# A change to a kernel

A Trainium2 kernel in raw Bass. Each change is traced through the code before it is run; then its result is given, and at the end why.

## The inputs

From the reference program:

~~~python
kernel_name = 'mk_xattn_ffn_d2_seqx_r4_27e445'
~~~

The reference program's inputs, by name, type and shape:

~~~text
x: float32 [4, 512, 256]
ctx_1024: float32 [4, 1601, 256]
mask_Bx1xSxS2_ik1: int32 [4, 1, 512, 1601]
L0_xattn_Wq: float32 [256, 256]
L0_xattn_bq: float32 [256]
L0_xattn_Wk: float32 [256, 256]
L0_xattn_bk: float32 [256]
L0_xattn_Wv: float32 [256, 256]
L0_xattn_bv: float32 [256]
L0_ffn_w_q: float32 [256, 512]
L0_ffn_w_k: float32 [256, 512]
L0_ffn_w_gate: float32 [256, 64]
L0_ffn_value_experts: float32 [8, 8, 256, 64]
L0_ffn_output_experts: float32 [8, 8, 64, 256]
L1_xattn_wq_w: float32 [256, 256]
L1_xattn_wq_b: float32 [256]
L1_xattn_wk_w: float32 [256, 256]
L1_xattn_wk_b: float32 [256]
L1_xattn_wv_w: float32 [256, 256]
L1_xattn_wv_b: float32 [256]
L1_xattn_fo_w: float32 [256, 256]
L1_xattn_fo_b: float32 [256]
L1_ffn_gate_weight: float32 [32, 256]
L1_ffn_gate_up_proj: float32 [32, 384, 256]
L1_ffn_down_proj: float32 [32, 256, 192]
~~~

## The kernel

This version passes the check below. Parts that the changes do not touch are left out, as marked.

~~~python
from contextlib import ExitStack, contextmanager
import numpy as np
import concourse.bass as bass
from concourse import mybir
ALU = mybir.AluOpType
ACT = mybir.ActivationFunctionType
AX_X = mybir.AxisListType.X
F32 = mybir.dt.float32
BF16 = mybir.dt.bfloat16
I32 = mybir.dt.int32
P = 128
NB, S, D = 4, 512, 256
SK = 1601
NT = S // P
NC = D // P
NKT = -(-SK // P)
KW = [min(P, SK - P * i) for i in range(NKT)]
BANK = 512
NKC = -(-SK // BANK)
KC = [min(BANK, SK - BANK * i) for i in range(NKC)]
# ... lines 21 to 25 left out
HC, DC = 16, 16
SCALE_C = float(D) ** -0.5
NG, GH = 4, 4
NS = 3
VW = 32
TERMS = [(0, 0), (0, 1), (0, 2), (1, 0), (1, 1), (2, 0)]
KROWS = len(TERMS) * DC
MASKED = -1e20
ED, KD = 32, 8
# ... lines 35 to 38 left out
class Build:
# ... lines 40 to 42 left out
    def sb(self, ctx, name, shape, dt=F32):
        return ctx.enter_context(self.nc.sbuf_tensor(name, shape, dt))
    def sem(self, name):
        s = self.ctx.enter_context(self.nc.semaphore(name))
        self.sems.append(s)
        return s
    @contextmanager
    def semaphores(self):
        self.sems = []
        with ExitStack() as self.ctx:
            yield
            numbers = sorted(s.num for s in self.sems)
            self.nc.sync.sem_clear(range(numbers[0], numbers[-1] + 1))
            self.nc.all_engine_barrier()
# ... lines 57 to 66 left out
def norm_vector(v, k, n, x, xn):
# ... lines 68 to 78 left out
def norm_scalar(act, k, n):
    act.wait_ge(n.aggr, NT)
    k.nc.scalar.activation(k.std[:, :], k.mv[:, :, 1], ACT.Sqrt, bias=k.eps[:, 0:1]).then_inc(n.std, 1)
def norm_tensor(pe, k, n, xn):
    for t in range(NT):
        pe.wait_ge(n.normed, t + 1)
        for c in range(NC):
            mm = pe.transpose(k.ps[:, c, t * P:(t + 1) * P], xn[:, t, c * P:(c + 1) * P], k.ident[:, :])
    mm.then_inc(n.turned, 1)
def turned_scalar(act, k, n, xT):
    act.wait_ge(n.turned, 1)
    k.nc.scalar.copy(xT[:, 0, :], k.ps[:, 0, :]).then_inc(n.xT_a, 1)
def turned_vector(v, k, n, xT):
    v.wait_ge(n.turned, 1)
    v.tensor_copy(xT[:, 1, :], k.ps[:, 1, :]).then_inc(n.xT_v, 1)
def turned_wait(eng, n):
    eng.wait_ge(n.xT_a, 1)
    eng.wait_ge(n.xT_v, 1)
def setup(k, A):
# ... lines 98 to 100 left out
    with ExitStack() as own:
        zeros = k.sb(own, "zeros", [P, NSLOT * D // P // ZFILL])
        block = own.enter_context(nc.Block())
        @block.gpsimd
        def _(g):
# ... lines 106 to 125 left out
        def _(v):
            v.memset(k.eps[:, :], EPS).then_inc(eps_done, 1)
            for e in range(EB):
                v.memset(k.desc[:, e:e + 1], float(EB - e)).then_inc(eps_done, 1)
            v.memset(k.gp[:, :, :], 0.0).then_inc(eps_done, 1)
            for i in range(KD):
                v.memset(k.number[:, i:i + 1], float(i + 1)).then_inc(eps_done, 1)
            for e in range(ED):
                v.memset(k.base[:, e:e + 1], float(CAP * e - NSLOT)).then_inc(eps_done, 1)
            v.memset(k.carry[:, :], 0.0).then_inc(eps_done, 1)
            v.memset(zeros[:, :], 0.0).then_inc(zeros_done, 1)
        @block.sync
        def _(sp):
            sp.wait_ge(zeros_done, 1)
            for i in range(ZFILL):
                sp.dma_start(k.table_in.rearrange("(i p r) d -> i p (r d)", i=ZFILL, p=P)[i], zeros[:, :]).then_inc(k.zeroed, 16)
            sp.wait_ge(k.zeroed, 16 * ZFILL)
            n = 0
            for dst, src in k.weights(A):
                sp.dma_start(dst, src).then_inc(loaded, 16)
                n += 1
            sp.wait_ge(loaded, 16 * n)
def attention_a(k, A, b):
    k.ld_vx, k.ld_ox = k.sem("ld_vx"), k.sem("ld_ox")
    nc, ps = k.nc, k.ps
# ... lines 151 to 156 left out
    with ExitStack() as own:
# ... lines 158 to 163 left out
        prob = k.sb(own, "a_prob", [P, 2, SK])
        pT = k.sb(own, "a_pT", [P, NKT, P])
        oT = k.sb(own, "a_oT", [P, NC, P])
        xb = k.sb(own, "a_xb", [P, NT, D])
        ctxT = k.sb(own, "a_ctxT", [P, NC, SK])
        block = own.enter_context(nc.Block())
        @block.sync
        def _(sp):
# ... lines 172 to 184 left out
        def _(g):
            g.wait_ge(ld_x, 16)
            g.tensor_tensor(xb[:, :, :], k.x[:, :, :], k.bvA[:, :].unsqueeze(1).to_broadcast([P, NT, D]),
                            ALU.add).then_inc(xb_done, 1)
        @block.tensor
        def _(pe):
# ... lines 191 to 208 left out
            def scores(t):
                if t == 0:
                    pe.wait_ge(qk_ev, NC)
                    pe.wait_ge(ld_ctxT, 16)
                else:
                    pe.wait_ge(exped, t)
                for i in range(NKC):
                    for c in range(NC):
                        mm = pe.matmul(ps[:, i, 0:KC[i]], qk[:, c, t * P:(t + 1) * P],
                                       ctxT[:, c, i * BANK:i * BANK + KC[i]], start=c == 0, stop=c == NC - 1)
                mm.then_inc(s_mm, 1)
# ... lines 220 to 261 left out
        def _(act):
            norm_scalar(act, k, n)
            turned_scalar(act, k, n, k.xT)
            for m in range(NC):
                act.wait_ge(q_mm, m + 1)
                nc.scalar.activation(qT[:, m, :], ps[:, 2 + m, :], ACT.Identity,
                                     bias=k.bqA[:, m:m + 1]).then_inc(q_ev, 1)
            for i in range(NT + 1):
# ... lines 270 to 276 left out
                if i >= 1:
                    t = i - 1
                    for g in (1, 3):
                        act.wait_ge(turned, NKC * t + g + 1)
                        w = min(4, NKT - 4 * g)
                        rows = P if w == 4 else KW[-1]
# ... lines 283 to 287 left out
        def _(v):
# ... lines 289 to 323 left out
def attention_b(k, A, b):
    nc, ps = k.nc, k.ps
    n = NormSems(k, "nb")
    (qk_mm, q_ev, k_ev, g_mm, g_exp, g_one, g_sig, g_top, g_eq, g_key, g_first, g_pick, g_gm, val_mm, val_mul,
     val_sum, val_two, s_mm, top, exped, rinv, gp_done, turned, g_turned, ev_a, ev_v, pv_mm, o_ev, sel_mm, out_mm, x_done, zero_q, split) = (
# ... lines 329 to 332 left out
    SC = [(1, 384), (2, 0), (1, 0), (0, 0)]
# ... lines 334 to 337 left out
    with ExitStack() as own:
# ... lines 339 to 348 left out
        prob = k.sb(own, "b_prob", [P, 2, 10 * P])
        pT = k.sb(own, "b_pT", [P, 10 * P])
        oT = k.sb(own, "b_oT", [P, S])
# ... lines 352 to 355 left out
        block = own.enter_context(nc.Block())
        @block.gpsimd
        def _(g):
            g.memset(qz[:, :, :], 0.0).then_inc(zero_q, 1)
            for u in range(HB * NT):
                h, t = u // NT, u % NT
                g.wait_ge(val_sum, u + 1)
                g.tensor_copy(val[:, t, h, 1, :], val[:, t, h, 0, :]).then_inc(val_two, 1)
        @block.tensor
        def _(pe):
# ... lines 366 to 389 left out
            def scores(h):
# ... lines 391 to 394 left out
                for o, t in enumerate(ORDER):
                    if h >= 1:
                        pe.wait_ge(exped, NT * (h - 1) + DONE[o])
                    bank, off = SC[t]
# ... lines 399 to 427 left out
            def values(h):
# ... lines 429 to 460 left out
        def _(act):
# ... lines 462 to 471 left out
            def probabilities(h):
                for o, t in enumerate(ORDER):
# ... lines 474 to 476 left out
                    bank, off = SC[t]
# ... lines 478 to 486 left out
            for h in range(HB):
# ... lines 488 to 493 left out
                nc.scalar.copy(oT[:, :], ps[:, 5, :]).then_inc(o_ev, 1)
        @block.vector
        def _(v):
            norm_vector(v, k, n, k.x, k.xn)
            turned_vector(v, k, n, k.xT)
            for m in range(HB // 2):
                v.wait_ge(qk_mm, 2 * m + 2)
                v.tensor_copy(kT[:, m, :], ps[:, 4 + m % 2, :]).then_inc(k_ev, 1)
            v.wait_ge(g_exp, 1)
            v.tensor_scalar(gate[:, 1, :], gate[:, 0, :], 1.0, None, ALU.add).then_inc(g_one, 1)
# ... lines 504 to 510 left out
            v.tensor_tensor(g8[0], g8[2], gtop[:, 0, :].unsqueeze(2).to_broadcast(wide), ALU.is_equal).then_inc(g_eq, 1)
            v.wait_ge(g_eq, 1)
            v.tensor_tensor(g8[1], g8[0], k.desc[:, :].unsqueeze(1).to_broadcast(wide), ALU.mult).then_inc(g_key, 1)
# ... lines 514 to 516 left out
            v.tensor_tensor(g8[0], g8[1], gtop[:, 1, :].unsqueeze(2).to_broadcast(wide), ALU.is_equal).then_inc(g_pick, 1)
            v.wait_ge(g_pick, 1)
            gma = gm[:, :, :, :].rearrange("p t h e -> p (t h) e")
            v.tensor_tensor(gma, g8[0], g8[2], ALU.mult).then_inc(g_gm, 1)
            v.wait_ge(g_gm, 1)
            for u in range(HB * NT):
# ... lines 523 to 526 left out
                v.tensor_tensor(tmp[:, u % 2, :].rearrange("p (e d) -> p e d", e=EB),
                                ps[:, u % 2, :].rearrange("p (e d) -> p e d", e=EB),
                                gm[:, t, h, :].unsqueeze(2).to_broadcast([P, EB, DB]), ALU.mult).then_inc(val_mul, 1)
                v.wait_ge(val_mul, u + 1)
                v.tensor_reduce(val[:, t, h, 0, :], tmp[:, u % 2, :].rearrange("p (e d) -> p d e", e=EB), AX_X,
                                ALU.add).then_inc(val_sum, 1)
            def maxima(h):
                for o, t in enumerate(ORDER):
                    v.wait_ge(s_mm, NT * h + DONE[o])
                    bank, off = SC[t]
                    v.tensor_reduce(mx[:, h, t:t + 1], ps[:, bank, off:off + (t + 1) * P], AX_X, ALU.max,
                                    negate=True).then_inc(top, 1)
            def split_gates(h):
# ... lines 540 to 543 left out
                v.tensor_tensor(gr[:, 0, :, :], gm[:, :, h, :], ri[:, h, :].unsqueeze(2).to_broadcast([P, NT, EB]),
                                ALU.mult).then_inc(gs, 1)
# ... lines 546 to 557 left out
            for h in range(HB):
# ... lines 559 to 564 left out
                v.tensor_copy(gT[:, :], ps[:, 4, 0:BANK // 2].bitcast(BF16)).then_inc(ev_v, 1)
# ... lines 566 to 568 left out
                for j in range(NJ):
                    v.wait_ge(sel_mm, NJ * h + j + 1)
                    v.tensor_tensor(og[:, h % 2, j, :], oT[:, :], ps[:, 3 + j % 2, :], ALU.mult).then_inc(ev_v, 1)
            v.wait_ge(out_mm, HB)
            for t in range(NT):
                v.tensor_tensor(k.x[:, t, :], k.x[:, t, :], ps[:, 6 + t // 2, (t % 2) * D:(t % 2 + 1) * D],
                                ALU.add).then_inc(x_done, 1)
def split3(v, sem, at, f, parts, rest):
    v.tensor_copy(parts[0], f).then_inc(sem, 1)
    v.wait_ge(sem, at + 1)
    v.tensor_tensor(rest, f, parts[0], ALU.subtract).then_inc(sem, 1)
    v.wait_ge(sem, at + 2)
    v.tensor_copy(parts[1], rest).then_inc(sem, 1)
# ... lines 582 to 698 stand in the diff
     o_nat, o_turned, oT_a, oT_v, f_mm, f_ev, xb_done, saved, ones) = (
        k.sem("d_" + x) for x in (
            "ld_m", "mx_mm", "mx_v", "neg", "split_m", "m_turned", "m_row", "s_mm", "exp", "pv_mm",
            "acc_ev", "acc_turned", "o_rec", "o_nat", "o_turned", "oT_a", "oT_v", "f_mm", "f_ev", "xb", "saved", "ones"))
    NU = NT * GH * NKC
    with ExitStack() as own:
        kS = k.sb(own, "kS", [P, NS, GH, SK + SK % 2], BF16)
        qS = k.sb(own, "qS", [P, NS, GH, S], BF16)
        mp = k.sb(own, "d_mp", [P, NT, GH, NKC])
        m1 = k.sb(own, "d_m1", [P, 2, NT * GH])
        m3 = k.sb(own, "d_m3", [P, NT, 3, GH], BF16)
        mrow = k.sb(own, "d_mrow", [3 * GH, S], BF16)
        prob = k.sb(own, "d_prob", [P, 2, GH, S])
        acc = k.sb(own, "d_acc", [P, S])
        rec = k.sb(own, "d_rec", [P, NT, GH])
# ... lines 714 to 740 stand in the diff
        @block.gpsimd
        def _(g):
            for i in range(NS):
                g.memset(kS[KROWS:KROWS + 3, i, :, :].rearrange("p h s -> p (h s)").bitcast(F32), TWO_ONES).then_inc(ones, 1)
# ... lines 745 to 750 stand in the diff
                t, h, i = u // (GH * NKC), u // NKC % GH, u % NKC
                n = NU * g + u
                if u == 0:
                    pe.wait_ge(ld_q[g % NS], 16 * len(TERMS) * (g // NS + 1))
                    pe.wait_ge(ld_k[g % NS], 16 * len(TERMS) * (g // NS + 1))
                if n >= 2:
                    pe.wait_ge(mx_v, n - 1)
                pe.matmul(ps[:, 5 + n % 2, 0:KC[i]], qS[0:KROWS, g % NS, h, t * P:(t + 1) * P],
                          kS[0:KROWS, g % NS, h, i * BANK:i * BANK + KC[i]], start=True, stop=True).then_inc(mx_mm, 1)
            def turn_maxima(g):
                pe.wait_ge(split_m, 4 * (g + 1))
                if g >= 2:
                    pe.wait_ge(o_nat, g - 1)
                for t in range(NT):
# ... lines 765 to 772 stand in the diff
                if g + i >= 1:
# ... lines 774 to 791 stand in the diff
                pe.wait_ge(m_row, min(g + 2, NG))
                if g >= 1:
                    pe.wait_ge(o_nat, g)
# ... lines 795 to 820 stand in the diff
                    pe.wait_ge(exped, 2 * NKT * NG)
                    pe.wait_ge(o_nat, NG)
                for c in range(NC):
                    mm = pe.transpose(ps[:, c, t * P:(t + 1) * P], oN[:, t, c * P:(c + 1) * P], k.ident[:, :])
            mm.then_inc(o_turned, 1)
            pe.wait_ge(oT_a, 1)
            pe.wait_ge(oT_v, 1)
            for t in range(NT):
                if t >= 2:
                    pe.wait_ge(f_ev, t - 1)
                for c in range(NC):
                    mm = pe.matmul(ps[:, 2 + t % 2, 0:D], oT[:, c, t * P:(t + 1) * P], k.woC[:, c, :],
                                   start=c == 0, stop=c == NC - 1)
# ... lines 834 to 839 stand in the diff
                    for a in range(2):
                        act.wait_ge(s_mm, 2 * (NKT * g + i) + a + 1)
                        if NKT * g + i >= 2:
                            act.wait_ge(pv_mm, NKT * g + i - 1)
                        nc.scalar.activation(prob[0:w, i % 2, 2 * a:2 * a + 2, :], ps[0:w, 2 * a:2 * a + 2, :],
                                             ACT.Exp, scale=SCALE_C).then_inc(exped, 1)
                act.wait_ge(pv_mm, NKT * (g + 1))
                if g >= 1:
                    act.wait_ge(acc_turned, g)
                nc.scalar.copy(acc[:, :], ps[:, 4, :]).then_inc(acc_ev, 1)
            act.wait_ge(o_turned, 1)
            nc.scalar.copy(oT[:, 0, :], ps[:, 0, :]).then_inc(oT_a, 1)
        @block.vector
        def _(v):
            def maxima(g):
                for u in range(NU):
                    t, h, i = u // (GH * NKC), u // NKC % GH, u % NKC
# ... lines 857 to 863 stand in the diff
                    v.wait_ge(split_m, 4 * g)
                v.tensor_reduce(m1[:, 0, :], mp[:, :, :, :].rearrange("p t h i -> p (t h) i"), AX_X, ALU.max,
                                negate=True).then_inc(neg, 1)
                v.wait_ge(neg, g + 1)
                if g >= 1:
                    v.wait_ge(m_turned, g)
                f = [m1[:, i, :].rearrange("p (t h) -> p t h", t=NT) for i in range(2)]
                split3(v, split_m, 4 * g, f[0], [m3[:, :, i, :] for i in range(3)], f[1])
# ... lines 872 to 874 left out
                v.tensor_copy(mrow[:, :], ps[0:3 * GH, 7, 0:BANK // 2].bitcast(BF16)).then_inc(m_row, 1)
            def outputs(g):
                v.wait_ge(acc_turned, g + 1)
                o = ps[:, 7, :].rearrange("p (t h c) -> p t h c", t=NT, h=GH)
                v.reciprocal(rec[:, :, :], o[:, :, :, DC]).then_inc(o_rec, 1)
                v.wait_ge(o_rec, g + 1)
# ... lines 881 to 886 stand in the diff
                    outputs(g - 1)
                if g + 1 < NG:
                    maxima(g + 1)
            outputs(NG - 1)
            v.wait_ge(o_turned, 1)
            v.tensor_copy(oT[:, 1, :], ps[:, 1, :]).then_inc(oT_v, 1)
            v.wait_ge(xb_done, 1)
            for t in range(NT):
                v.wait_ge(f_mm, t + 1)
                v.tensor_tensor(k.x[:, t, :], ps[:, 2 + t % 2, 0:D], xb[:, t, :], ALU.add).then_inc(f_ev, 1)
def route(k, A, b):
    nc, ps = k.nc, k.ps
    n = NormSems(k, "nd")
    (l_mm, l_top, l_sub, exped, top8, out8, picked, den, rden, weight, step, counted, slotted, saved) = (
        k.sem("r_" + x) for x in (
            "l_mm", "l_top", "l_sub", "exp", "top8", "out8", "picked", "den", "rden", "weight", "step", "counted",
            "slotted", "saved"))
    with ExitStack() as own:
# ... lines 905 to 908 left out
        rest = k.sb(own, "r_rest", [P, NT, ED])
# ... lines 910 to 922 left out
        block = own.enter_context(nc.Block())
        @block.tensor
        def _(pe):
            norm_tensor(pe, k, n, k.xn)
            turned_wait(pe, n)
# ... lines 928 to 941 left out
        def _(act):
            norm_scalar(act, k, n)
            turned_scalar(act, k, n, k.xT)
            act.wait_ge(l_sub, 1)
            nc.scalar.activation(e[:, :, :], logit[:, :, :], ACT.Exp).then_inc(exped, 1)
        @block.vector
        def _(v):
# ... lines 949 to 959 left out
            for t in range(NT):
                v.wait_ge(top8, t + 1)
                v.match_replace(rest[:, t, :], best[:, t, :], e[:, t, :], -1.0).then_inc(out8, 1)
            v.wait_ge(out8, NT)
            v.tensor_scalar(sel[:, :, :], rest[:, :, :], 0.0, None, ALU.is_lt).then_inc(picked, 1)
            v.tensor_scalar(selb[:, :, :], rest[:, :, :], 0.0, None, ALU.is_lt).then_inc(picked, 1)
            v.tensor_reduce(dn[:, 0, :], best[:, :, :], AX_X, ALU.add).then_inc(den, 1)
# ... lines 967 to 969 left out
            v.tensor_tensor(w[:, :, :], e[:, :, :], dn[:, 1, :].unsqueeze(2).to_broadcast(wide), ALU.mult).then_inc(weight, 1)
            v.wait_ge(picked, 1)
            a, z, s, m = sel, c0, 1, 0
            while s < ED:
                v.tensor_tensor(z[:, :, s:], a[:, :, s:], a[:, :, 0:ED - s], ALU.add).then_inc(step, 1)
# ... lines 975 to 978 left out
            v.tensor_tensor(z[:, :, :], a[:, :, :], sel[:, :, :], ALU.mult).then_inc(step, 1)
            v.wait_ge(step, m + 1)
            four = [P, NT, KD, ED]
            v.tensor_tensor(hot[:, :, :, :], z[:, :, :].unsqueeze(2).to_broadcast(four),
                            k.number[:, :].unsqueeze(1).unsqueeze(3).to_broadcast(four), ALU.is_equal).then_inc(step, 1)
            v.wait_ge(counted, 1)
            pps = ps[:, 3, 0:NT * ED].rearrange("p (t e) -> p t e", e=ED)
            v.tensor_tensor(pos[:, :, :], pps, k.carry[:, :].unsqueeze(1).to_broadcast(wide), ALU.add).then_inc(step, 1)
            v.wait_ge(step, m + 3)
            v.tensor_tensor(k.carry[:, :], k.carry[:, :], ps[:, 3, NT * ED:(NT + 1) * ED], ALU.add).then_inc(step, 1)
# ... lines 989 to 1008 left out
        def _(g):
            g.wait_ge(slotted, 1)
            g.wait_ge(k.zeroed, 16 * ZFILL)
            for t in range(NT):
                for i in range(KD):
                    j = t * KD + i
                    g.indirect_dma_start(out=k.table_in[:, :], out_offset=bass.IndirectOffsetOnAxis(
                        ap=slot[:, j:j + 1], axis=0), in_=k.xn[:, t, :], in_offset=None,
                        bounds_check=NSLOT - 1, oob_is_err=False).then_inc(k.scattered, 16)
            g.wait_ge(k.scattered, (b + 1) * (16 * NT * KD))
        @block.sync
        def _(sp):
            sp.wait_ge(slotted, 2)
            sp.dma_start(k.slots[bass.ds(b, 1)].rearrange("a p j -> p (a j)"), slot[:, :]).then_inc(saved, 16)
            sp.dma_start(k.choice_w[bass.ds(b, 1)].rearrange("a p j -> p (a j)"), wk[:, :]).then_inc(saved, 16)
            sp.wait_ge(saved, 32)
def experts(k, A):
    nc, ps = k.nc, k.ps
# ... lines 1027 to 1029 left out
    stored = [k.sem(f"e_stored{i}") for i in range(2)]
    FH = FD // 2
    with ExitStack() as own:
# ... lines 1033 to 1040 left out
        block = own.enter_context(nc.Block())
        @block.sync
        def _(sp):
            for e in range(ED):
                if e >= 3:
                    sp.wait_ge(d_mm, e - 2)
                i = e % 3
                sp.dma_start(buf[:, i], k.table_in[e * CAP:(e + 1) * CAP].rearrange("(s p) d -> p s d", p=P)).then_inc(ld[i], 16)
                sp.dma_start(up[:, i], A["D_up"][e].rearrange("(c p) f -> p c f", p=P)).then_inc(ld[i], 16)
                sp.dma_start(down[:, i], A["D_down"][e].rearrange("(j f) d -> f j d", f=FH)).then_inc(ld[i], 16)
        @block.tensor
        def _(pe):
# ... lines 1053 to 1088 left out
        def _(act):
# ... lines 1090 to 1113 left out
        def _(v):
            v.memset(zrow[:, :], 0.0).then_inc(zero_row, 1)
            def read_out(e):
                v.wait_ge(d_mm, e + 1)
                if e >= 2:
                    v.wait_ge(stored[e % 2], 16 * (e // 2))
                v.tensor_copy(o[:, e % 2].rearrange("p s d -> p (s d)"), ps[:, 6 + e % 2, :]).then_inc(o_ev, 1)
            for e in range(ED):
# ... lines 1122 to 1125 left out
                v.tensor_tensor(hT[:, e % 2].rearrange("p c s -> p (c s)"), sg[:, e % 2].rearrange("p c s -> p (c s)"),
                                ps[0:FH, 4 + e % 2, :], ALU.mult).then_inc(h_done, 1)
# ... lines 1128 to 1130 left out
def combine(k, out):
    nc = k.nc
    NTT = NB * NT
    ld_x = [k.sem(f"g_x{i}") for i in range(2)]
    stored = [k.sem(f"g_out{i}") for i in range(2)]
    ld_w, acc = k.sem("g_ld_w"), k.sem("g_acc")
    with ExitStack() as own:
        slot = k.sb(own, "g_slot", [P, NB, NT * KD], I32)
        wk = k.sb(own, "g_wk", [P, NB, NT * KD])
        rows = k.sb(own, "g_rows", [P, 2, KD, D])
        x = k.sb(own, "g_x", [P, 2, D])
        block = own.enter_context(nc.Block())
# ... lines 1143 to 1145 left out
        def _(sp):
            sp.dma_start(slot[:, :, :], k.slots.rearrange("b p j -> p b j")).then_inc(ld_w, 16)
            sp.dma_start(wk[:, :, :], k.choice_w.rearrange("b p j -> p b j")).then_inc(ld_w, 16)
            for t in range(NTT + 1):
                if t < NTT:
                    if t >= 2:
                        sp.wait_ge(stored[t % 2], 16 * (t // 2))
                    sp.dma_start(x[:, t % 2, :], xt[t]).then_inc(ld_x[t % 2], 16)
                if t >= 1:
                    sp.wait_ge(acc, KD * t)
                    sp.dma_start(ot[t - 1], x[:, (t - 1) % 2, :]).then_inc(stored[(t - 1) % 2], 16)
            for i in range(2):
                sp.wait_ge(stored[i], 16 * (NTT // 2))
        @block.gpsimd
        def _(g):
            g.wait_ge(ld_w, 32)
            for t in range(NTT):
                if t >= 2:
                    g.wait_ge(acc, KD * (t - 1))
                for i in range(KD):
                    j = (t % NT) * KD + i
                    g.indirect_dma_start(out=rows[:, t % 2, i, :], out_offset=None, in_=k.table_out[:, :],
                                         in_offset=bass.IndirectOffsetOnAxis(ap=slot[:, t // NT, j:j + 1], axis=0),
                                         bounds_check=NSLOT, oob_is_err=False).then_inc(k.gathered[t % 2], 16)
        @block.vector
        def _(v):
            v.wait_ge(ld_w, 32)
            for t in range(NTT):
                v.wait_ge(ld_x[t % 2], 16 * (t // 2 + 1))
                v.wait_ge(k.gathered[t % 2], 16 * KD * (t // 2 + 1))
                for i in range(KD):
                    j = (t % NT) * KD + i
                    if i:
                        v.wait_ge(acc, KD * t + i)
                    v.scalar_tensor_tensor(out=x[:, t % 2, :], in0=rows[:, t % 2, i, :], scalar=wk[:, t // NT, j:j + 1],
                                           in1=x[:, t % 2, :], op0=ALU.mult, op1=ALU.add).then_inc(acc, 1)
class Row(Build):
    def __init__(self, nc, ctx):
        super().__init__(nc, ctx)
        def sb(name, shape, dt=F32):
            return self.sb(ctx, name, shape, dt)
        def dram(name, shape, dt):
            return nc.dram_tensor(name, shape, dt, kind="Internal").ap()
        self.ps = ctx.enter_context(nc.psum_tensor("ps", [P, 8, BANK], F32))
        self.ident = sb("ident", [P, P])
        self.identb = sb("identb", [P, P], BF16)
# ... lines 1192 to 1199 left out
        self.x = sb("x", [P, NT, D])
        self.xn = sb("xn", [P, NT, D])
        self.xT = sb("xT", [P, NC, S])
        self.gp = sb("gp", [P, NT, P], BF16)
        self.wqA, self.wkTA, self.wvA = (sb(x, [P, NC, D]) for x in ("wqA", "wkTA", "wvA"))
        self.bqA, self.bkA, self.bqC, self.bkC = (sb(x, [P, NC]) for x in ("bqA", "bkA", "bqC", "bkC"))
        self.bvA, self.bvC, self.boC = (sb(x, [P, D]) for x in ("bvA", "bvC", "boC"))
        self.wqB, self.wkB = (sb(x, [P, NC, HB * DB]) for x in ("wqB", "wkB"))
# ... lines 1208 to 1214 stand in the diff
        self.slots = dram("slots", [NB, P, NT * KD], I32)
        self.choice_w = dram("choice_w", [NB, P, NT * KD], F32)
        self.onesb = sb("onesb", [P, P], BF16)
        self.before = sb("before", [P, P], BF16)
        self.number = sb("number", [P, KD])
        self.base = sb("base", [P, ED])
        self.carry = sb("carry", [P, ED])
        self.wgD = sb("wgD", [P, NC, ED])
        self.zeroed = ctx.enter_context(nc.semaphore("zeroed"))
        self.scattered = ctx.enter_context(nc.semaphore("scattered"))
        self.gathered = [ctx.enter_context(nc.semaphore(f"gathered{i}")) for i in range(2)]
    def weights(self, A):
        for dst, src in ((self.wqA, "A_wq"), (self.wkTA, "A_wkT"), (self.wvA, "A_wv"), (self.wqB, "B_wq"),
                         (self.wkB, "B_wk"), (self.wgB, "B_wg"), (self.wqC, "C_wq"), (self.wkC, "C_wk"),
                         (self.wvC, "C_wv"), (self.woC, "C_wo"), (self.wgD, "D_wg")):
            yield dst[:, :, :], A[src].rearrange("(c p) n -> p c n", p=P)
        for dst, src in ((self.bqA, "A_bq"), (self.bkA, "A_bk"), (self.bqC, "C_bq"), (self.bkC, "C_bk")):
            yield dst[:, :], A[src]
        for dst, src in ((self.bvA, "A_bv"), (self.bvC, "C_bv"), (self.boC, "C_bo")):
            yield dst[:, :], A[src].partition_broadcast(P)
def program(nc, A, out):
    with ExitStack() as whole:
# ... lines 1237 to 1242 stand in the diff
                k.oxB = k.sb(second, "oxB", [P, HB, NJ, D])
# ... lines 1244 to 1255 stand in the diff
            combine(k, out)
def layouts(i):
    import numpy as _np
    c = _np.ascontiguousarray
    vx, ox = _np.asarray(i["L0_ffn_value_experts"]), _np.asarray(i["L0_ffn_output_experts"])
    ctx, mask = _np.asarray(i["ctx_1024"]), _np.asarray(i["mask_Bx1xSxS2_ik1"])[:, 0]
    T = lambda x: _np.asarray(x).T
    cols = lambda x: _np.asarray(x).reshape(-1, 128).T
    a = {
        "x": i["x"], "ctx": ctx, "ctxT": ctx.transpose(0, 2, 1), "mask": mask, "maskT": mask.transpose(0, 2, 1),
# ... lines 1266 to 1278 left out
def kernel(**inputs):
# ... lines 1280 to 1282 left out
    arrays, A = {}, {}
    for name, a in layouts(inputs).items():
        arrays[f"in_{name}"] = a
        A[name] = nc.dram_tensor(f"in_{name}", a.shape, mybir.dt.from_np(a.dtype), kind="ExternalInput").ap()
# ... lines 1287 to 1290 left out
~~~

## The check

Each version is built for the chip and then run in the instruction-level simulator with its race detector on. The run must end, and the outputs must be finite and agree with the reference within bounds. A version can fail by a data race, a semaphore race, a deadlock, NaN or inf, wrong values, a read of memory that it has not written, or a refusal by the build. The simulator fills memory that was never written with NaN and refuses most reads of bytes that still belong to an earlier tile.

## Change 1, to the kernel above

~~~diff
--- before.py
+++ after.py
@@ -582,117 +582,80 @@
     v.wait_ge(sem, at + 3)
     v.tensor_tensor(parts[2], rest, parts[1], ALU.subtract).then_inc(sem, 1)
     return at + 4
-def project_c(k, A, b, vaug):
+def context_c(k, A, b):
+    nc, ps = k.nc, k.ps
+    ld_ctxT = [k.sem(f"x_ld_ctxT{i}") for i in range(2)]
+    (k_mm, k_ev, v_mm, v_ev, split_k, stored) = (
+        k.sem("x_" + x) for x in ("k_mm", "k_ev", "v_mm", "v_ev", "split_k", "stored"))
+    with ExitStack() as own:
+        kf = k.sb(own, "x_kf", [P, NC, SK])
+        k3 = k.sb(own, "x_k3", [P, 2, 3, NC, SK], BF16)
+        rest = k.sb(own, "x_rest", [P, 2, SK])
+        vf = k.sb(own, "x_vf", [P, 2, NKT, D])
+        ctxT = k.sb(own, "x_ctxT", [P, 2, NC, SK])
+        block = own.enter_context(nc.Block())
+        @block.sync
+        def _(sp):
+            for r in range(2):
+                sp.dma_start(ctxT[:, r], A["ctxT"][bass.ds(2 * b + r, 1)].rearrange("a (c p) s -> p (a c) s", p=P)).then_inc(ld_ctxT[r], 16)
+            for r in range(2):
+                for m in range(NC):
+                    sp.wait_ge(split_k, 4 * (NC * r + m + 1))
+                    sp.dma_start(k.k_parts[bass.ds(2 * b + r, 1), :, m * P:(m + 1) * P, :].rearrange("a i p s -> p (a i) s"),
+                                 k3[:, r, :, m, :]).then_inc(stored, 16)
+                sp.wait_ge(v_ev, NKT * (r + 1))
+                sp.dma_start(k.v_all[bass.ds(2 * b + r, 1)].rearrange("a p t d -> p (a t) d"), vf[:, r]).then_inc(stored, 16)
+            sp.wait_ge(stored, 16 * 2 * (NC + 1))
+        @block.tensor
+        def _(pe):
+            for r in range(2):
+                pe.wait_ge(ld_ctxT[r], 16)
+                for m in range(NC):
+                    for i in range(NKC):
+                        if r + m:
+                            pe.wait_ge(k_ev, NKC * (NC * r + m - 1) + i + 1)
+                        for c in range(NC):
+                            mm = pe.matmul(ps[:, i, 0:KC[i]], k.wkC[:, c, m * P:(m + 1) * P],
+                                           ctxT[:, r, c, i * BANK:i * BANK + KC[i]], start=c == 0, stop=c == NC - 1)
+                        mm.then_inc(k_mm, 1)
+                for i in range(NKT):
+                    n = NKT * r + i
+                    if n >= 4:
+                        pe.wait_ge(v_ev, n - 3)
+                    for c in range(NC):
+                        mm = pe.matmul(ps[0:KW[i], 4 + n % 4, 0:D], ctxT[:, r, c, i * P:i * P + KW[i]], k.wvC[:, c, :],
+                                       start=c == 0, stop=c == NC - 1)
+                    mm.then_inc(v_mm, 1)
+        @block.scalar
+        def _(act):
+            for r in range(2):
+                for m in range(NC):
+                    if r:
+                        act.wait_ge(split_k, 4 * (m + 1) - 2)
+                    for i in range(NKC):
+                        act.wait_ge(k_mm, NKC * (NC * r + m) + i + 1)
+                        nc.scalar.activation(kf[:, m, i * BANK:i * BANK + KC[i]], ps[:, i, 0:KC[i]], ACT.Identity,
+                                             bias=k.bkC[:, m:m + 1]).then_inc(k_ev, 1)
+        @block.vector
+        def _(v):
+            at = 0
+            for r in range(2):
+                for m in range(NC):
+                    v.wait_ge(k_ev, NKC * (NC * r + m + 1))
+                    if at >= 8:
+                        v.wait_ge(split_k, at - 4)
+                    at = split3(v, split_k, at, kf[:, m, :], [k3[:, r, i, m, :] for i in range(3)], rest[:, m % 2, :])
+                for i in range(NKT):
+                    n = NKT * r + i
+                    v.wait_ge(v_mm, n + 1)
+                    v.tensor_tensor(vf[0:KW[i], r, i, :], ps[0:KW[i], 4 + n % 4, 0:D], k.bvC[0:KW[i], :], ALU.add).then_inc(v_ev, 1)
+def attention_c(k, A, b):
     nc, ps = k.nc, k.ps
     n = NormSems(k, "nc")
     ld_maskN = [k.sem(f"c_ld_maskN{i}") for i in range(2)]
     ld_maskT = [k.sem(f"c_ld_maskT{i}") for i in range(2)]
-    (ld_ctxT, k_mm, k_ev, v_mm, v_ev, q_mm, q_ev, split_k, split_q, stored, biasN, biasT, tail) = (
-        k.sem("c_" + x) for x in ("ld_ctxT", "k_mm", "k_ev", "v_mm", "v_ev", "q_mm", "q_ev",
-                                  "split_k", "split_q", "stored", "biasN", "biasT", "tail"))
-    with ExitStack() as own:
-        kf = k.sb(own, "c_kf", [P, NC, SK])
-        k3 = k.sb(own, "c_k3", [P, 3, NC, SK], BF16)
-        qf = k.sb(own, "c_qf", [P, NC, S])
-        q3 = k.sb(own, "c_q3", [P, 3, NC, S], BF16)
-        rest = k.sb(own, "c_rest", [P, NC, SK])
-        ctxT = k.sb(own, "c_ctxT", [P, NC, SK])
-        rawN = k.sb(own, "c_rawN", [P, 2, SK], I32)
-        rawT = k.sb(own, "c_rawT", [P, 2, 2, S], I32)
-        block = own.enter_context(nc.Block())
-        pairs = [(i, min(2, NKT - i)) for i in range(0, NKT, 2)]
-        @block.gpsimd
-        def _(g):
-            g.memset(vaug[:, :, :, DC:DC + 1], 1.0).then_inc(tail, 1)
-            g.memset(vaug[:, :, :, DC + 1:VW], 0.0).then_inc(tail, 1)
-            for j, (i, w) in enumerate(pairs):
-                g.wait_ge(ld_maskT[j % 2], 16 * (j // 2 + 1))
-                g.tensor_scalar(k.maskT[0:KW[i], i:i + w, :], rawT[0:KW[i], j % 2, 0:w, :], 0.0, MASKED, ALU.is_equal,
-                                ALU.mult).then_inc(biasT, 1)
-        @block.tensor
-        def _(pe):
-            pe.wait_ge(ld_ctxT, 16)
-            for m in range(NC):
-                for i in range(NKC):
-                    if m:
-                        pe.wait_ge(k_ev, i + 1)
-                    for c in range(NC):
-                        mm = pe.matmul(ps[:, 2 + i, 0:KC[i]], k.wkC[:, c, m * P:(m + 1) * P],
-                                       ctxT[:, c, i * BANK:i * BANK + KC[i]], start=c == 0, stop=c == NC - 1)
-                    mm.then_inc(k_mm, 1)
-            norm_tensor(pe, k, n, k.xn)
-            for i in range(NKT):
-                if i >= 2:
-                    pe.wait_ge(v_ev, i - 1)
-                for c in range(NC):
-                    mm = pe.matmul(ps[0:KW[i], 6 + i % 2, 0:D], ctxT[:, c, i * P:i * P + KW[i]], k.wvC[:, c, :],
-                                   start=c == 0, stop=c == NC - 1)
-                mm.then_inc(v_mm, 1)
-            turned_wait(pe, n)
-            pe.wait_ge(k_ev, NC * NKC)
-            for m in range(NC):
-                for c in range(NC):
-                    mm = pe.matmul(ps[:, 2 + m, :], k.wqC[:, c, m * P:(m + 1) * P], k.xT[:, c, :],
-                                   start=c == 0, stop=c == NC - 1)
-                mm.then_inc(q_mm, 1)
-        @block.scalar
-        def _(act):
-            norm_scalar(act, k, n)
-            for m in range(NC):
-                for i in range(NKC):
-                    act.wait_ge(k_mm, NKC * m + i + 1)
-                    nc.scalar.activation(kf[:, m, i * BANK:i * BANK + KC[i]], ps[:, 2 + i, 0:KC[i]], ACT.Identity,
-                                         bias=k.bkC[:, m:m + 1]).then_inc(k_ev, 1)
-            turned_scalar(act, k, n, k.xT)
-            for m in range(NC):
-                act.wait_ge(q_mm, m + 1)
-                nc.scalar.activation(qf[:, m, :], ps[:, 2 + m, :], ACT.Identity,
-                                     bias=k.bqC[:, m:m + 1]).then_inc(q_ev, 1)
-        @block.vector
-        def _(v):
-            norm_vector(v, k, n, k.x, k.xn)
-            turned_vector(v, k, n, k.xT)
-            for i in range(NKT):
-                v.wait_ge(v_mm, i + 1)
-                v.tensor_tensor(vaug[0:KW[i], i, :, 0:DC], ps[0:KW[i], 6 + i % 2, 0:D].rearrange("p (h d) -> p h d", d=DC),
-                                k.bvC[0:KW[i], :].rearrange("p (h d) -> p h d", d=DC), ALU.add).then_inc(v_ev, 1)
-            at = 0
-            v.wait_ge(q_ev, NC)
-            split3(v, split_q, 0, qf[:, :, :], [q3[:, i, :, :] for i in range(3)], rest[:, :, 0:S])
-            v.wait_ge(split_q, 4)
-            for m in range(NC):
-                v.wait_ge(k_ev, NKC * (m + 1))
-                at = split3(v, split_k, at, kf[:, m, :], [k3[:, i, m, :] for i in range(3)], rest[:, m, :])
-            for t in range(NT):
-                v.wait_ge(ld_maskN[t % 2], 16 * (t // 2 + 1))
-                v.tensor_scalar(k.maskN[:, t, :], rawN[:, t % 2, :], 0.0, MASKED, ALU.is_equal,
-                                ALU.mult).then_inc(biasN, 1)
-        @block.sync
-        def _(sp):
-            sp.dma_start(ctxT[:, :, :], A["ctxT"][bass.ds(b, 1)].rearrange("a (c p) s -> p (a c) s", p=P)).then_inc(ld_ctxT, 16)
-            for t in range(2):
-                sp.dma_start(rawN[:, t % 2, :], A["mask"][bass.ds(b, 1), t * P:(t + 1) * P].rearrange(
-                    "a p s -> p (a s)")).then_inc(ld_maskN[t % 2], 16)
-            for j, (i, w) in enumerate(pairs):
-                if j >= 2:
-                    sp.wait_ge(biasT, j - 1)
-                rows = KW[i + w - 1]
-                sp.dma_start(rawT[0:rows, j % 2, 0:w, :], A["maskT"][bass.ds(b, 1), i * P:i * P + (w - 1) * P + rows].rearrange(
-                    "a (w p) s -> p (a w) s", w=w)).then_inc(ld_maskT[j % 2], 16)
-            sp.wait_ge(split_q, 4)
-            for i in range(3):
-                sp.dma_start(k.q_parts[i].rearrange("(c p) s -> p c s", p=P), q3[:, i, :, :]).then_inc(stored, 16)
-            for m in range(NC):
-                sp.wait_ge(split_k, 4 * (m + 1))
-                for i in range(3):
-                    sp.dma_start(k.k_parts[i, m * P:(m + 1) * P, :], k3[:, i, m, :]).then_inc(stored, 16)
-            for t in range(2, NT):
-                sp.wait_ge(biasN, t - 1)
-                sp.dma_start(rawN[:, t % 2, :], A["mask"][bass.ds(b, 1), t * P:(t + 1) * P].rearrange(
-                    "a p s -> p (a s)")).then_inc(ld_maskN[t % 2], 16)
-            sp.wait_ge(stored, 16 * 3 * (1 + NC))
-def attention_c(k, A, b, vaug):
-    nc, ps = k.nc, k.ps
+    (ld_v, v_ev, q_mm, q_ev, split_q, stored, biasN, biasT, tail) = (
+        k.sem("c_" + x) for x in ("ld_v", "v_ev", "q_mm", "q_ev", "split_q", "stored", "biasN", "biasT", "tail"))
     ld_k = [k.sem(f"d_ld_k{i}") for i in range(NS)]
     ld_q = [k.sem(f"d_ld_q{i}") for i in range(NS)]
     (ld_m, mx_mm, mx_v, neg, split_m, m_turned, m_row, s_mm, exped, pv_mm, acc_ev, acc_turned, o_rec,
@@ -714,27 +677,56 @@
         oN = k.sb(own, "d_oN", [P, NT, D])
         oT = k.sb(own, "d_oT", [P, NC, S])
         xb = k.sb(own, "d_xb", [P, NT, D])
+        maskN = k.sb(own, "maskN", [P, NT, SK], BF16)
+        maskT = k.sb(own, "maskT", [P, NKT, S], BF16)
+        vaug = k.sb(own, "vaug", [P, NKT, HC, VW])
+        q3 = k.sb(own, "c_q3", [P, 3, NC, S], BF16)
+        rawN = k.sb(own, "c_rawN", [P, 2, SK], I32)
+        rawT = k.sb(own, "c_rawT", [P, 2, 2, S], I32)
+        qf, rest = oT, oN[:, :, :].rearrange("p t d -> p (t d)").rearrange("p (c s) -> p c s", c=NC)
+        vf = prob[:, :, :, :].rearrange("p a h s -> p (a h s)")[:, 0:NKT * D].rearrange("p (t d) -> p t d", d=D)
         block = own.enter_context(nc.Block())
+        pairs = [(i, min(2, NKT - i)) for i in range(0, NKT, 2)]
+        def load_q(eng, g):
+            for r, (i, j) in enumerate(TERMS):
+                eng.dma_start(qS[r * DC:(r + 1) * DC, g % NS, :, :], k.q_parts[j, g * GH * DC:(g + 1) * GH * DC].rearrange(
+                    "(h d) s -> d h s", d=DC)).then_inc(ld_q[g % NS], 16)
         @block.sync
         def _(sp):
-            def load(g):
-                if g >= NS:
-                    sp.wait_ge(s_mm, 2 * NKT * (g - NS + 1))
+            def load_k(g):
                 for r, (i, j) in enumerate(TERMS):
-                    sp.dma_start(qS[r * DC:(r + 1) * DC, g % NS, :, :], k.q_parts[j, g * GH * DC:(g + 1) * GH * DC].rearrange(
-                        "(h d) s -> d h s", d=DC)).then_inc(ld_q[g % NS], 16)
-                for r, (i, j) in enumerate(TERMS):
-                    sp.dma_start(kS[r * DC:(r + 1) * DC, g % NS, :, 0:SK], k.k_parts[i, g * GH * DC:(g + 1) * GH * DC].rearrange(
-                        "(h d) s -> d h s", d=DC)).then_inc(ld_k[g % NS], 16)
-            for g in range(NS):
-                load(g)
+                    sp.dma_start(kS[r * DC:(r + 1) * DC, g % NS, :, 0:SK], k.k_parts[bass.ds(b, 1), i, g * GH * DC:(g + 1) * GH * DC].rearrange(
+                        "a (h d) s -> d (a h) s", d=DC)).then_inc(ld_k[g % NS], 16)
+            def load_maskN(t):
+                sp.dma_start(rawN[:, t % 2, :], A["mask"][bass.ds(b, 1), t * P:(t + 1) * P].rearrange(
+                    "a p s -> p (a s)")).then_inc(ld_maskN[t % 2], 16)
+            load_maskN(0)
+            load_k(0)
+            load_maskN(1)
+            sp.dma_start(vf[:, 0:NKT - 1, :], k.v_all[bass.ds(b, 1), :, 0:NKT - 1, :].rearrange("a p t d -> p (a t) d")).then_inc(ld_v, 16)
+            sp.dma_start(vf[0:KW[-1], NKT - 1, :], k.v_all[bass.ds(b, 1), 0:KW[-1], NKT - 1, :].rearrange("a p d -> p (a d)")).then_inc(ld_v, 16)
+            for t in range(2, NT):
+                sp.wait_ge(biasN, t - 1)
+                load_maskN(t)
+            for j, (i, w) in enumerate(pairs):
+                if j >= 2:
+                    sp.wait_ge(biasT, j - 1)
+                rows = KW[i + w - 1]
+                sp.dma_start(rawT[0:rows, j % 2, 0:w, :], A["maskT"][bass.ds(b, 1), i * P:i * P + (w - 1) * P + rows].rearrange(
+                    "a (w p) s -> p (a w) s", w=w)).then_inc(ld_maskT[j % 2], 16)
+            sp.wait_ge(stored, 16)
+            for g in range(1, NS):
+                load_k(g)
+                load_q(sp, g)
             for g in range(NG):
                 sp.wait_ge(m_row, g + 1)
                 for i in range(3):
                     sp.dma_start(qS[KROWS + i:KROWS + i + 1, g % NS, :, :],
                                  mrow[i * GH:(i + 1) * GH, :]).then_inc(ld_m, 16)
                 if g >= 1 and g + NS - 1 < NG:
-                    load(g + NS - 1)
+                    sp.wait_ge(s_mm, 2 * NKT * g)
+                    load_k(g + NS - 1)
+                    load_q(sp, g + NS - 1)
             sp.wait_ge(f_ev, NT)
             sp.dma_start(k.x_mid[bass.ds(b, 1)].rearrange("a (t p) d -> p (a t) d", p=P), k.x[:, :, :]).then_inc(saved, 16)
             sp.wait_ge(saved, 16)
@@ -745,6 +737,12 @@
             g.wait_ge(ones, NS)
             g.tensor_tensor(xb[:, :, :], k.x[:, :, :], k.boC[:, :].unsqueeze(1).to_broadcast([P, NT, D]),
                             ALU.add).then_inc(xb_done, 1)
+            g.memset(vaug[:, :, :, DC:DC + 1], 1.0).then_inc(tail, 1)
+            g.memset(vaug[:, :, :, DC + 1:VW], 0.0).then_inc(tail, 1)
+            for j, (i, w) in enumerate(pairs):
+                g.wait_ge(ld_maskT[j % 2], 16 * (j // 2 + 1))
+                g.tensor_scalar(maskT[0:KW[i], i:i + w, :], rawT[0:KW[i], j % 2, 0:w, :], 0.0, MASKED, ALU.is_equal,
+                                ALU.mult).then_inc(biasT, 1)
         @block.tensor
         def _(pe):
             def maxima(g, u):
@@ -765,8 +763,10 @@
                     mm = pe.transpose(ps[0:3 * GH, 7, 0:BANK // 2].bitcast(BF16)[:, t * P:(t + 1) * P],
                                       m3[:, t, :, :].rearrange("p a h -> p (a h)"), k.identb[:, :])
                 mm.then_inc(m_turned, 1)
-            def scores(g, i, a):
+            def scores(g, i, a, between):
                 w = KW[i]
+                if g == 0 and a == 0 and i % 2 == 0:
+                    pe.wait_ge(biasT, i // 2 + 1)
                 if i == 0 and a == 0:
                     pe.wait_ge(ld_m, 48 * (g + 1))
                     pe.wait_ge(ones, min(g + 1, NS))
@@ -774,18 +774,25 @@
                     pe.wait_ge(exped, 2 * (NKT * g + i) - 1 + a)
                 for j in range(2):
                     h = 2 * a + j
-                    pe.matmul(ps[0:w, h, :], k.identb[0:w, 0:w], k.maskT[0:w, i, :], start=True, stop=False)
+                    pe.matmul(ps[0:w, h, :], k.identb[0:w, 0:w], maskT[0:w, i, :], start=True, stop=False)
                     mm = pe.matmul(ps[0:w, h, :], kS[0:KROWS + 3, g % NS, h, i * P:i * P + w],
                                    qS[0:KROWS + 3, g % NS, h, :], start=False, stop=True)
-                mm.then_inc(s_mm, 1)
-            def values(g, i):
+                    if j:
+                        mm.then_inc(s_mm, 1)
+                    between()
+            def values(g, i, between):
                 w = KW[i]
                 pe.wait_ge(exped, 2 * (NKT * g + i) + 2)
+                if g == 0 and i == 0:
+                    pe.wait_ge(tail, 2)
+                    pe.wait_ge(v_ev, 2)
                 if g >= 1 and i == 0:
                     pe.wait_ge(acc_ev, g)
                 for h in range(GH):
                     mm = pe.matmul(ps[VW * h:VW * (h + 1), 4, :], vaug[0:w, i, GH * g + h, :],
                                    prob[0:w, i % 2, h, :], start=i == 0, stop=i == NKT - 1)
+                    if h == 1:
+                        between()
                 mm.then_inc(pv_mm, 1)
             def turn_out(g):
                 pe.wait_ge(acc_ev, g + 1)
@@ -795,26 +802,35 @@
                 for t in range(NT):
                     mm = pe.transpose(ps[:, 7, t * P:(t + 1) * P], acc[:, t * P:(t + 1) * P], k.ident[:, :])
                 mm.then_inc(acc_turned, 1)
+            norm_tensor(pe, k, n, k.xn)
+            turned_wait(pe, n)
+            for m in range(NC):
+                for c in range(NC):
+                    mm = pe.matmul(ps[:, 2 + m, :], k.wqC[:, c, m * P:(m + 1) * P], k.xT[:, c, :],
+                                   start=c == 0, stop=c == NC - 1)
+                mm.then_inc(q_mm, 1)
             for u in range(NU):
                 maxima(0, u)
             turn_maxima(0)
             for g in range(NG):
-                u = 0
+                chunks = iter(range(NU if g + 1 < NG else 0))
+                def maximum():
+                    u = next(chunks, None)
+                    if u is not None:
+                        maxima(g + 1, u)
                 for i in range(NKT):
-                    scores(g, i, 0)
-                    scores(g, i, 1)
+                    scores(g, i, 0, maximum)
+                    scores(g, i, 1, maximum)
                     if i == 0 and g >= 1:
                         turn_out(g - 1)
                     if i >= 1:
-                        values(g, i - 1)
-                    if g + 1 < NG:
-                        for _ in range(6):
-                            if u < NU:
-                                maxima(g + 1, u)
-                                u += 1
-                        if i == NKT - 1:
-                            turn_maxima(g + 1)
-                values(g, NKT - 1)
+                        values(g, i - 1, maximum)
+                if g + 1 < NG:
+                    for u in chunks:
+                        maxima(g + 1, u)
+                values(g, NKT - 1, lambda: None)
+                if g + 1 < NG:
+                    turn_maxima(g + 1)
             turn_out(NG - 1)
             for t in range(NT):
                 if t == 0:
@@ -834,6 +850,21 @@
                 mm.then_inc(f_mm, 1)
         @block.scalar
         def _(act):
+            norm_scalar(act, k, n)
+            turned_scalar(act, k, n, k.xT)
+            for m in range(NC):
+                act.wait_ge(q_mm, m + 1)
+                nc.scalar.activation(qf[:, m, :], ps[:, 2 + m, :], ACT.Identity,
+                                     bias=k.bqC[:, m:m + 1]).then_inc(q_ev, 1)
+            act.wait_ge(split_q, 4)
+            act.dma_start(k.q_parts.rearrange("i (c p) s -> p i c s", p=P), q3[:, :, :, :]).then_inc(stored, 16)
+            act.wait_ge(stored, 16)
+            load_q(act, 0)
+            act.wait_ge(ld_v, 32)
+            act.wait_ge(tail, 2)
+            nc.scalar.copy(vaug[:, 0:NKT - 1, :, 0:DC], vf[:, 0:NKT - 1, :].rearrange("p t (h d) -> p t h d", d=DC)).then_inc(v_ev, 1)
+            nc.scalar.copy(vaug[0:KW[-1], NKT - 1, :, 0:DC], vf[0:KW[-1], NKT - 1, :].rearrange("p (h d) -> p h d", d=DC)).then_inc(v_ev, 1)
+            act.wait_ge(v_ev, 2)
             for g in range(NG):
                 for i in range(NKT):
                     w = KW[i]
@@ -857,7 +888,7 @@
                     n = NU * g + u
                     v.wait_ge(mx_mm, n + 1)
                     bank = ps[:, 5 + n % 2, 0:KC[i]]
-                    v.tensor_tensor_reduce(bank, bank, k.maskN[:, t, i * BANK:i * BANK + KC[i]], 1.0, -3.0e38,
+                    v.tensor_tensor_reduce(bank, bank, maskN[:, t, i * BANK:i * BANK + KC[i]], 1.0, -3.0e38,
                                            ALU.add, ALU.max, mp[:, t, h, i:i + 1]).then_inc(mx_v, 1)
                 v.wait_ge(mx_v, NU * (g + 1))
                 if g >= 1:
@@ -881,6 +912,20 @@
                 v.tensor_tensor(oN[:, :, GH * DC * g:GH * DC * (g + 1)].rearrange("p t (h c) -> p t h c", h=GH),
                                 o[:, :, :, 0:DC], rec[:, :, :].unsqueeze(3).to_broadcast([P, NT, GH, DC]),
                                 ALU.mult).then_inc(o_nat, 1)
+            norm_vector(v, k, n, k.x, k.xn)
+            turned_vector(v, k, n, k.xT)
+            def bias(t):
+                v.wait_ge(ld_maskN[t % 2], 16 * (t // 2 + 1))
+                v.tensor_scalar(maskN[:, t, :], rawN[:, t % 2, :], 0.0, MASKED, ALU.is_equal,
+                                ALU.mult).then_inc(biasN, 1)
+            bias(0)
+            bias(1)
+            v.wait_ge(q_ev, NC)
+            split3(v, split_q, 0, qf[:, :, :], [q3[:, i, :, :] for i in range(3)], rest)
+            for t in range(2, NT):
+                bias(t)
+            v.wait_ge(biasN, NT)
+            v.wait_ge(split_q, 4)
             maxima(0)
             for g in range(NG):
                 if g >= 1:
@@ -1208,7 +1253,8 @@
         self.wgB = sb("wgB", [P, NC, HB * EB])
         self.wqC, self.wkC, self.wvC, self.woC = (sb(x, [P, NC, D]) for x in ("wqC", "wkC", "wvC", "woC"))
         self.q_parts = dram("q_parts", [3, D, S], BF16)
-        self.k_parts = dram("k_parts", [3, D, SK], BF16)
+        self.k_parts = dram("k_parts", [NB, 3, D, SK], BF16)
+        self.v_all = dram("v_all", [NB, P, NKT, D], F32)
         self.x_mid = dram("x_mid", [NB, S, D], F32)
         self.table_in = dram("table_in", [NSLOT, D], F32)
         self.table_out = dram("table_out", [NSLOT + 1, D], F32)
@@ -1237,6 +1283,9 @@
         k = Row(nc, whole)
         with k.semaphores():
             setup(k, A)
+        with nc.Fori(0, NB // 2) as b:
+            with k.semaphores():
+                context_c(k, A, b)
         with nc.Fori(0, NB) as b:
             with k.semaphores(), ExitStack() as second:
                 k.vxB = k.sb(second, "vxB", [P, NC, HB, EB * DB])
@@ -1244,12 +1293,7 @@
                 attention_a(k, A, b)
                 attention_b(k, A, b)
             with k.semaphores():
-                with ExitStack() as third:
-                    k.maskN = k.sb(third, "maskN", [P, NT, SK], BF16)
-                    k.maskT = k.sb(third, "maskT", [P, NKT, S], BF16)
-                    vaug = k.sb(third, "vaug", [P, NKT, HC, VW])
-                    project_c(k, A, b, vaug)
-                    attention_c(k, A, b, vaug)
+                attention_c(k, A, b)
                 route(k, A, b)
         with k.semaphores():
             experts(k, A)
~~~

### Trace

1. Hunks in order.
- `project_c` goes. `context_c` arrives: two batch rows per trip, `x_` semaphores, banks 0-3 for K and 4-7 for V, DRAM `k_parts` and `v_all`.
- `attention_c` gains `c_` semaphores, in place of project_c's.
- It gains `maskN`, `maskT`, `vaug`, `q3`, `rawN`, `rawT`. `qf` aliases `oT`, `rest` aliases `oN`, `vf` aliases `prob`. The sync queue loads masks, K, V and Q.
- GpSimd gets the `vaug` memsets and `maskT`.
- `scores` and `values` take `between`. The tensor loop spreads `maxima(g + 1, u)` through `between`, and `turn_maxima(g + 1)` moves to the end.
- Scalar gets the norm, `qf`, the `q_parts` store, `load_q(act, 0)` and the `vaug` copies.
- Vector gets the norm, `bias` and the Q split ahead of `maxima(0)`.
- `Row` resizes `k_parts` and adds `v_all`. `program` adds a loop over `NB // 2`.

2. Space. `attention_c` tiles per partition: kS 38448, qS 12288, small ones 1504, prob 16384, acc and rec 2112, oN, oT and xb 12288, maskN 12808, maskT 13312, vaug 26624, q3 6144, rawN 12808, rawT 8192. The sum is 162912 bytes. About 208 KiB is usable, so about 49900 remain for the persistent tiles, some of whose sizes are left out. The printed ones (among them x, xn, xT 12288; B weights 8704; C weights 8192; A weights 6144; biases about 3 KiB) do not suggest an overflow. `context_c` needs 12808 + 38424 + 12808 + 26624 + 25616 = 116280, which is less.

3. `context_c` banks. At r=0, m=1, i=0 the tensor engine waits `k_ev` for NKC*0+0+1 = 1, the read of bank 0. At r=1, m=0, i=3 it waits 4*1+3+1 = 8, the last read of bank 3. V at n=4 waits `v_ev` 1 before reusing bank 4; n=25 waits 22, the reader of n=21 in the same bank 5. These hold.

4. Does scalar overwrite `kf` while it is being split? For r=1, m=0 it waits `split_k` 2: copy and subtract, the only readers of `f`, are done. For m=1 it waits 6. Each split step waits for its predecessor, except the last; `rest[:, m % 2]` is reused at `at = 8` after waiting for 4, which covers the final subtract of that slot. Closed.

5. Are all bytes of the V store written? `vf[0:KW[i], r, i, :]` writes 65 rows for i=12 (1601-1536), while `sp.dma_start(k.v_all[...], vf[:, r])` sends 128 partitions. Rows 65 to 127 of tile 12 have no writer in this block. The load takes `0:KW[-1]` only, so these bytes reach no result. Whether a plain DMA copy of such bytes is refused rests on the simulator; the Trainium skill does not say. It stays a possible earlier failure.

6. Aliases. `vf` takes 3328 of the 4096 elements of `prob`; scalar reads it, waits `v_ev` 2, and only then runs the first Exp into `prob`. `qf` in `oT` is read by the split; scalar waits `split_q` 4 long before rewriting `oT`. `rest` in `oN` is covered by `v.wait_ge(split_q, 4)`. The aliases hold.

7. Startup order. Vector needs `ld_maskN` for tiles 0 and 1, issued by sync before any wait. Scalar needs `q_mm`, then `split_q`, which vector supplies after `bias(1)`. Sync's `stored` wait is met by scalar's store, and its `biasT` waits are met by GpSimd. No cycle. `scores` waits `biasT` i//2+1 for even i, covering both tiles of a pair; `values` waits `tail` 2 and `v_ev` 2.

8. Tensor loop, g=0. NU = 4*4*4 = 64. Before the loop come u=0..63 of group 0 and `turn_maxima(0)`. `chunks` then runs over group 1. Vector, after `maxima(0)`, has no `outputs` call at g=0 and enters `maxima(1)` at once, so every `pe.wait_ge(mx_v, n - 1)` is served. At n=66 the wait for 65 is met by vector's n=64. `for u in chunks` drains any remainder, and `turn_maxima(1)` waits `split_m` 8, which vector produces. g=0 finishes.

9. Tensor loop, g=1. Can `between` outrun vector? Each `scores` call runs `between()` for j=0 and j=1, so `scores(1, 0, 0)` and `scores(1, 0, 1)` make four calls: `maxima(2, 0)` to `maxima(2, 3)`. Their n are 128, 129, 130 and 131, and the waits are `mx_v` >= 127, 128, 129 and 130. After vector's `maxima(0)` and `maxima(1)`, `mx_v` stands at 128. The first two pass; the third, the first `between` of `scores(1, 0, 1)`, needs 129.

10. Who supplies `mx_v` 129? Vector at u=0 of `maxima(2)`. Its loop at g=1 reads `if g >= 1:` / `outputs(g - 1)` before `maxima(g + 1)`. `outputs(0)` opens with `v.wait_ge(acc_turned, g + 1)`, a wait for 1. The only increment is the end of `turn_out(0)`, called on the tensor queue by `if i == 0 and g >= 1: turn_out(g - 1)`, after both `scores` calls.

11. Is there another way out? Tensor is blocked inside `scores(1, 0, 1)`, so `turn_out(0)` is not reached. Vector is blocked in `outputs(0)`, so `maxima(2)` does not begin. Neither scalar nor GpSimd nor sync increments `mx_v` or `acc_turned`. The old code called `turn_out` before any group g+1 maxima; the diff inverts that. The cycle does not depend on timing.

12. Other places: the maxima write banks 5 and 6, while scores use 0-3, values use 4 and the turns use 7, so interleaving does not break an accumulation group. The K reload waits `s_mm` 26 at g=1, when group 0's scores are finished; its maxima finished earlier.

13. Weighing. The cycle tensor `mx_v` >= 129, vector `acc_turned` >= 1 is certain at group 1 of the first batch row. The unwritten rows in the V store come earlier, but count only if the simulator checks DMA sources of that kind. The forecast is a hang.

Verdict before the run: it deadlocks (chance of passing: 3 in 100).

### Result

The version read memory that it had not written, or went out of bounds.

~~~text
RuntimeError: Attempt to read data for sbuf tensor x_vf (id: 47) accessed memory that's partially uninitialized
~~~

## Trying a fix

Step 5 named this read: `x_vf` is `vf` in `context_c`, whose 128-partition store takes rows 65 to 127 of tile 12, unwritten. The store needs the load's two shapes. Steps 9 to 11 name a cycle behind it, so `turn_out` moves ahead of the third group g+1 maximum.

~~~diff
--- before.py
+++ after.py
@@ -605,6 +605,9 @@
                                  k3[:, r, :, m, :]).then_inc(stored, 16)
                 sp.wait_ge(v_ev, NKT * (r + 1))
-                sp.dma_start(k.v_all[bass.ds(2 * b + r, 1)].rearrange("a p t d -> p (a t) d"), vf[:, r]).then_inc(stored, 16)
-            sp.wait_ge(stored, 16 * 2 * (NC + 1))
+                sp.dma_start(k.v_all[bass.ds(2 * b + r, 1), :, 0:NKT - 1, :].rearrange("a p t d -> p (a t) d"),
+                             vf[:, r, 0:NKT - 1, :]).then_inc(stored, 16)
+                sp.dma_start(k.v_all[bass.ds(2 * b + r, 1), 0:KW[-1], NKT - 1, :].rearrange("a p d -> p (a d)"),
+                             vf[0:KW[-1], r, NKT - 1, :]).then_inc(stored, 16)
+            sp.wait_ge(stored, 16 * 2 * (NC + 2))
         @block.tensor
         def _(pe):
@@ -821,7 +824,7 @@
                 for i in range(NKT):
                     scores(g, i, 0, maximum)
-                    scores(g, i, 1, maximum)
                     if i == 0 and g >= 1:
                         turn_out(g - 1)
+                    scores(g, i, 1, maximum)
                     if i >= 1:
                         values(g, i - 1, maximum)
~~~

The two stores send only written rows, and the final wait grows to 128 for eight stores. At g=1 the two maxima before `turn_out(0)` need `mx_v` 127 and 128, both supplied by `maxima(1)`; `turn_out(0)` needs `acc_ev` 1 and `m_row` 2, also already on their way. Vector then leaves `outputs(0)` and serves the rest. No tile is added. The remaining risk is a race or a left-out line in `attention_c`, which the first error kept from running. Chance of passing: 82 in 100.

The patched version passed the check.

The run confirms that the two hunks together pass the check; the patched version was not run on a chip. The store hunk cures the read itself, as the unwritten rows are no longer sent. The cycle never ran, so the `turn_out` hunk is not proven alone. With it, `scores(g, 0, 1)` queues behind the waits of `turn_out(g - 1)`. Passing an empty `between` to that call would also break the cycle.

## Why change 1 failed

The deciding rule is that a DMA source must be wholly written, whatever becomes of the copied bytes; it comes from the stated check. Before the change no V tile was stored: vector wrote V straight into `vaug` by `0:KW[i]` rows, and its readers named the same rows.

On a chip this store alone would harm nothing: it copies stale bytes into rows 65 to 127 of `v_all` tile 12, and the later load takes only `0:KW[-1]`, as do the copy into `vaug` and the matmul on `vaug[0:w, i, ...]`. Only the checker objects to it.

The trace in hindsight. Step 5 found the lines and the rows, then left the case open as a matter that "rests on the simulator". The stated check lists a read of unwritten memory as a failure and exempts no DMA. `context_c` also runs before the loop that calls `attention_c`, so this fault had to come first; step 13 ranked it below the later one. Step 4 also words one thing wrongly: the last step of `split3` does wait for its predecessor, with `v.wait_ge(sem, at + 3)`; what has no wait inside `split3` is the final subtract's own completion. That changes nothing in the result.

The cycle of steps 9 to 11 follows from the printed code, but no run reached it.

To carry over. When a new store or load covers a tile whose last block is ragged, compare the rows its source names with the rows its writer fills; in this check a DMA that reads unwritten SBUF fails even if nobody uses the bytes.
